# Split, double-buffered tail for the last batch's second MLP layer, with a fused scale-and-add on the vector engine

A Trainium2 kernel in raw Bass, reviewed for correctness before it was run.

## The reference

~~~python
import numpy as np
import jax
import jax.numpy as jnp
def _softmax(x, axis=-1):
    return jax.nn.softmax(x, axis=axis)
def _gelu(x):
    return jax.nn.gelu(x, approximate=True)
def _silu(x):
    return jax.nn.silu(x)
def _sigmoid(x):
    return jax.nn.sigmoid(x)
def _layernorm(x, axis=-1, eps=1e-05):
    m = jnp.mean(x, axis=axis, keepdims=True)
    v = jnp.var(x, axis=axis, keepdims=True)
    return (x - m) / jnp.sqrt(v + eps)
def _scatter_add(tgt, idx, src, axis=0):
    return tgt.at[idx].add(src)
def _segment_sum(src, seg, n):
    return jax.ops.segment_sum(src, seg, n)
kernel_name = 'mk_xattn_ffn_d2_seqx_r8_19fb0f'
def setup_inputs(seed: int=0):
    np.random.seed(seed)
    _w = jnp.asarray
    def _rec_inputs():
        import jax
        import jax.numpy as jnp
        _rk = jax.random.key(seed)
        x = -0.0003929 + 0.9999 * jax.random.normal(jax.random.fold_in(_rk, 1), (16, 128, 256), jnp.float32)
        _lenS = 128 - jax.random.randint(jax.random.fold_in(_rk, 7), (16,), 0, max(1, 128 // 4) + 1, jnp.int32)
        _lenS2 = 128 - jax.random.randint(jax.random.fold_in(_rk, 8), (16,), 0, max(1, 128 // 4) + 1, jnp.int32)
        _ctx_2048P = jax.random.normal(jax.random.fold_in(_rk, 11), (16, 16, 256), jnp.float32)
        _ctx_2048c = jax.random.dirichlet(jax.random.fold_in(_rk, 511), 0.3 * jnp.ones((16,), jnp.float32), (16, 128))
        _ctx_2048t = jnp.einsum('bsk,bkd->bsd', _ctx_2048c, _ctx_2048P)
        _ctx_2048t = _ctx_2048t * jax.lax.rsqrt(jnp.mean(jnp.square(_ctx_2048t)) + 1e-12) * 0.953939
        ctx_2048 = 2.81802e-05 + 1.00001 * (_ctx_2048t + 0.3 * jax.random.normal(jax.random.fold_in(_rk, 611), (16, 128, 256), jnp.float32))
        return (x, ctx_2048)
    x, ctx_2048 = _rec_inputs()
    def _L0_xattn_setup():
        import jax, jax.numpy as jnp
        import numpy as np
        HIDDEN = 256
        NUM_HEADS = 16
        HEAD_DIM = HIDDEN // NUM_HEADS
        CHUNK = 128
        SCALE = HEAD_DIM ** (-0.5)
        def _chunked_causal_attention(q, k, v):
            B, H, S, D = q.shape
            n_chunks = S // CHUNK
            kc = k.reshape(B, H, n_chunks, CHUNK, D).transpose(2, 0, 1, 3, 4)
            vc = v.reshape(B, H, n_chunks, CHUNK, D).transpose(2, 0, 1, 3, 4)
            j0s = jnp.arange(n_chunks) * CHUNK
            q_idx = jnp.arange(S)[:, None]
            k_off = jnp.arange(CHUNK)[None, :]
            out0 = jnp.zeros_like(q)
            m0 = jnp.full((B, H, S, 1), -jnp.inf, dtype=q.dtype)
            s0 = jnp.zeros((B, H, S, 1), dtype=q.dtype)
            def step(carry, inputs):
                out, m, s = carry
                kj, vj, j0 = inputs
                scores = jnp.einsum('bhqd,bhkd->bhqk', q, kj) * SCALE
                causal = j0 + k_off > q_idx
                scores = jnp.where(causal[None, None], -jnp.inf, scores)
                chunk_max = scores.max(axis=-1, keepdims=True)
                new_m = jnp.maximum(m, chunk_max)
                exp_old = jnp.exp(m - new_m)
                exp_c = jnp.exp(scores - new_m)
                new_s = s * exp_old + exp_c.sum(axis=-1, keepdims=True)
                out = out * (s / new_s) * exp_old + jnp.einsum('bhqk,bhkd->bhqd', exp_c / new_s, vj)
                return ((out, new_m, new_s), None)
            (out, _, _), _ = jax.lax.scan(step, (out0, m0, s0), (kc, vc, j0s))
            return out
        key = jax.random.key(seed)
        kq, kk, kv = jax.random.split(key, 3)
        B, S = (2, 512)
        return {'query': jax.random.normal(kq, (B, S, HIDDEN), dtype=jnp.float32), 'key': jax.random.normal(kk, (B, S, HIDDEN), dtype=jnp.float32), 'value': jax.random.normal(kv, (B, S, HIDDEN), dtype=jnp.float32)}
    _L0_xattn_all = _L0_xattn_setup()
    _L0_xattn_in = {k: v for k, v in _L0_xattn_all.items() if k in ()}
    del _L0_xattn_all
    def _L0_ffn_setup():
        import jax, jax.numpy as jnp
        import numpy as np
        B, S, D_IN, D_OUT, E, R = (4, 256, 256, 256, 8, 16)
        SCALING = 32.0 / 16.0
        key = jax.random.key(seed)
        ks = jax.random.split(key, 7)
        return {'x': jax.random.normal(ks[0], (B, S, D_IN), jnp.float32), 'base_w': jax.random.normal(ks[1], (D_OUT, D_IN), jnp.float32) * 0.02, 'base_b': jax.random.normal(ks[2], (D_OUT,), jnp.float32) * 0.02, 'router_w': jax.random.normal(ks[3], (E, D_IN), jnp.float32) * 0.02, 'router_b': jax.random.normal(ks[4], (E,), jnp.float32) * 0.02, 'lora_A': jax.random.normal(ks[5], (E, D_IN, R), jnp.float32) * 0.02, 'lora_B': jax.random.normal(ks[6], (E, R, D_OUT), jnp.float32) * 0.02}
    _L0_ffn_all = _L0_ffn_setup()
    _L0_ffn_in = {k: v for k, v in _L0_ffn_all.items() if k in ('base_w', 'base_b', 'router_w', 'router_b', 'lora_A', 'lora_B')}
    del _L0_ffn_all
    def _L1_xattn_setup():
        import jax, jax.numpy as jnp
        import numpy as np
        N_HEAD = 8
        key = jax.random.key(seed)
        k1, k2, k3 = jax.random.split(key, 3)
        B, D, L = (4, 128, 256)
        q = jax.random.normal(k1, (B, D, L), dtype=jnp.float32)
        k = jax.random.normal(k2, (B, D, L), dtype=jnp.float32)
        v = jax.random.normal(k3, (B, D, L), dtype=jnp.float32)
        gamma = jnp.ones((), dtype=jnp.float32)
        return {'q': q, 'k': k, 'v': v, 'gamma': gamma}
    _L1_xattn_all = _L1_xattn_setup()
    _L1_xattn_in = {k: v for k, v in _L1_xattn_all.items() if k in ('gamma',)}
    del _L1_xattn_all
    def _L1_ffn_setup():
        import jax, jax.numpy as jnp
        import numpy as np
        DIM = 256
        HIDDEN = 1024
        EPS = 1e-06
        def rms_norm(x, gamma):
            var = jnp.mean(x * x, axis=-1, keepdims=True)
            return x * jax.lax.rsqrt(var + EPS) * gamma
        def activation_quant(x):
            scale = 127.0 / jnp.maximum(jnp.max(jnp.abs(x), axis=-1, keepdims=True), 1e-05)
            return jnp.clip(jnp.round(x * scale), -128.0, 127.0) / scale
        def weight_quant(w):
            scale = 1.0 / jnp.maximum(jnp.mean(jnp.abs(w)), 1e-05)
            return jnp.clip(jnp.round(w * scale), -1.0, 1.0) / scale
        def bit_linear(x, w):
            xq = x + jax.lax.stop_gradient(activation_quant(x) - x)
            wq = w + jax.lax.stop_gradient(weight_quant(w) - w)
            return jnp.einsum('bsi,oi->bso', xq, wq)
        key = jax.random.key(seed)
        k_x, k_w1, k_w2 = jax.random.split(key, 3)
        x = jax.random.normal(k_x, (4, 256, DIM), dtype=jnp.float32)
        b1 = 1.0 / np.sqrt(DIM)
        b2 = 1.0 / np.sqrt(HIDDEN)
        w1 = jax.random.uniform(k_w1, (HIDDEN, DIM), dtype=jnp.float32, minval=-b1, maxval=b1)
        w2 = jax.random.uniform(k_w2, (DIM, HIDDEN), dtype=jnp.float32, minval=-b2, maxval=b2)
        gamma = jnp.ones((DIM,), dtype=jnp.float32)
        return {'x': x, 'w1': w1, 'w2': w2, 'gamma': gamma}
    _L1_ffn_all = _L1_ffn_setup()
    _L1_ffn_in = {k: v for k, v in _L1_ffn_all.items() if k in ('w1', 'w2', 'gamma')}
    del _L1_ffn_all
    return {'x': x, 'ctx_2048': ctx_2048, 'L0_ffn_base_w': _L0_ffn_in['base_w'], 'L0_ffn_base_b': _L0_ffn_in['base_b'], 'L0_ffn_router_w': _L0_ffn_in['router_w'], 'L0_ffn_router_b': _L0_ffn_in['router_b'], 'L0_ffn_lora_A': _L0_ffn_in['lora_A'], 'L0_ffn_lora_B': _L0_ffn_in['lora_B'], 'L1_xattn_gamma': _L1_xattn_in['gamma'], 'L1_ffn_w1': _L1_ffn_in['w1'], 'L1_ffn_w2': _L1_ffn_in['w2'], 'L1_ffn_gamma': _L1_ffn_in['gamma']}
def reference(x, ctx_2048, L0_ffn_base_w, L0_ffn_base_b, L0_ffn_router_w, L0_ffn_router_b, L0_ffn_lora_A, L0_ffn_lora_B, L1_xattn_gamma, L1_ffn_w1, L1_ffn_w2, L1_ffn_gamma):
    import jax
    import jax.numpy as jnp
    def _L0_xattn_ref(query, key, value):
        import jax, jax.numpy as jnp
        import numpy as np
        HIDDEN = 256
        NUM_HEADS = 16
        HEAD_DIM = HIDDEN // NUM_HEADS
        CHUNK = 128
        SCALE = HEAD_DIM ** (-0.5)
        def _chunked_causal_attention(q, k, v):
            B, H, S, D = q.shape
            n_chunks = S // CHUNK
            kc = k.reshape(B, H, n_chunks, CHUNK, D).transpose(2, 0, 1, 3, 4)
            vc = v.reshape(B, H, n_chunks, CHUNK, D).transpose(2, 0, 1, 3, 4)
            j0s = jnp.arange(n_chunks) * CHUNK
            q_idx = jnp.arange(S)[:, None]
            k_off = jnp.arange(CHUNK)[None, :]
            out0 = jnp.zeros_like(q)
            m0 = jnp.full((B, H, S, 1), -jnp.inf, dtype=q.dtype)
            s0 = jnp.zeros((B, H, S, 1), dtype=q.dtype)
            def step(carry, inputs):
                out, m, s = carry
                kj, vj, j0 = inputs
                scores = jnp.einsum('bhqd,bhkd->bhqk', q, kj) * SCALE
                causal = j0 + k_off > q_idx
                scores = jnp.where(causal[None, None], -jnp.inf, scores)
                chunk_max = scores.max(axis=-1, keepdims=True)
                new_m = jnp.maximum(m, chunk_max)
                exp_old = jnp.exp(m - new_m)
                exp_c = jnp.exp(scores - new_m)
                new_s = s * exp_old + exp_c.sum(axis=-1, keepdims=True)
                out = out * (s / new_s) * exp_old + jnp.einsum('bhqk,bhkd->bhqd', exp_c / new_s, vj)
                return ((out, new_m, new_s), None)
            (out, _, _), _ = jax.lax.scan(step, (out0, m0, s0), (kc, vc, j0s))
            return out
        B, S, _ = query.shape
        q = query.reshape(B, S, NUM_HEADS, HEAD_DIM).transpose(0, 2, 1, 3)
        k = key.reshape(B, S, NUM_HEADS, HEAD_DIM).transpose(0, 2, 1, 3)
        v = value.reshape(B, S, NUM_HEADS, HEAD_DIM).transpose(0, 2, 1, 3)
        out = _chunked_causal_attention(q, k, v)
        return out.transpose(0, 2, 1, 3).reshape(B, S, HIDDEN)
    def _L0_ffn_ref(x, base_w, base_b, router_w, router_b, lora_A, lora_B):
        import jax, jax.numpy as jnp
        import numpy as np
        B, S, D_IN, D_OUT, E, R = (4, 256, 256, 256, 8, 16)
        SCALING = 32.0 / 16.0
        b, s, d_in = x.shape
        n = b * s
        e = lora_A.shape[0]
        d_out = lora_B.shape[-1]
        result = jnp.einsum('bsd,od->bso', x, base_w) + base_b
        logits = jnp.einsum('bsd,ed->bse', x, router_w) + router_b
        probs = jax.nn.softmax(logits.astype(jnp.float32), axis=-1)
        top_vals, top_idx = jax.lax.top_k(probs, 2)
        top_vals = top_vals / jnp.sum(top_vals, axis=-1, keepdims=True)
        top_vals = top_vals.astype(x.dtype)
        flat_idx = top_idx.reshape(n, 2)
        flat_val = top_vals.reshape(n, 2)
        gate = jnp.zeros((n, e), x.dtype).at[jnp.arange(n)[:, None], flat_idx].set(flat_val)
        xf = x.reshape(n, d_in)
        mid = jnp.einsum('nd,edr->ner', xf, lora_A)
        mid = mid * gate[:, :, None]
        lora_out = jnp.einsum('ner,erd->nd', mid, lora_B)
        return result + SCALING * lora_out.reshape(b, s, d_out)
    def _L1_xattn_ref(q, k, v, gamma):
        import jax, jax.numpy as jnp
        import numpy as np
        N_HEAD = 8
        B, Dq, Lq = q.shape
        Dv, Lk = (v.shape[-2], v.shape[-1])
        h = N_HEAD
        dq = Dq // h
        dv = Dv // h
        qh = q.reshape(B, h, dq, Lq)
        kh = k.reshape(B, h, dq, Lk)
        vh = v.reshape(B, h, dv, Lk)
        scale = 1.0 / jnp.sqrt(jnp.asarray(dq, dtype=q.dtype))
        qk = jnp.einsum('bhdq,bhdl->bhql', qh, kh) * scale
        sm = jax.nn.softmax(qk, axis=-1)
        ret = jnp.einsum('bhql,bhdl->bhdq', sm, vh)
        ret = ret.reshape(B, Dv, Lq)
        return gamma * ret
    def _L1_ffn_ref(x, w1, w2, gamma):
        import jax, jax.numpy as jnp
        import numpy as np
        DIM = 256
        HIDDEN = 1024
        EPS = 1e-06
        def rms_norm(x, gamma):
            var = jnp.mean(x * x, axis=-1, keepdims=True)
            return x * jax.lax.rsqrt(var + EPS) * gamma
        def activation_quant(x):
            scale = 127.0 / jnp.maximum(jnp.max(jnp.abs(x), axis=-1, keepdims=True), 1e-05)
            return jnp.clip(jnp.round(x * scale), -128.0, 127.0) / scale
        def weight_quant(w):
            scale = 1.0 / jnp.maximum(jnp.mean(jnp.abs(w)), 1e-05)
            return jnp.clip(jnp.round(w * scale), -1.0, 1.0) / scale
        def bit_linear(x, w):
            xq = x + jax.lax.stop_gradient(activation_quant(x) - x)
            wq = w + jax.lax.stop_gradient(weight_quant(w) - w)
            return jnp.einsum('bsi,oi->bso', xq, wq)
        h = bit_linear(rms_norm(x, gamma), w1)
        h = jax.nn.gelu(h, approximate=False)
        return bit_linear(h, w2)
    x = x + _L0_xattn_ref(_layernorm(x, axis=-1), ctx_2048, ctx_2048)
    x = x + _L0_ffn_ref(_layernorm(x, axis=-1), L0_ffn_base_w, L0_ffn_base_b, L0_ffn_router_w, L0_ffn_router_b, L0_ffn_lora_A, L0_ffn_lora_B)
    x = x + _L1_xattn_ref(_layernorm(x, axis=-1), ctx_2048, ctx_2048, L1_xattn_gamma)
    x = x + _L1_ffn_ref(_layernorm(x, axis=-1), L1_ffn_w1, L1_ffn_w2, L1_ffn_gamma)
    return x
_drawn_inputs = setup_inputs
def setup_inputs(seed=0):
    import zlib
    import numpy as np
    out = dict(_drawn_inputs(seed))
    spreads = {'L1_ffn_gamma': (1.0, 0.6)}
    factors = {'L0_ffn_base_b': 2.681, 'L0_ffn_router_w': 2.673, 'L0_ffn_router_b': 8.0}
    for name, (base, spread) in spreads.items():
        noise = np.random.default_rng([zlib.crc32(name.encode()), seed]).standard_normal(out[name].shape)
        drawn = base * np.exp(spread * noise) if base else spread * noise
        out[name] = jnp.asarray(drawn.astype(out[name].dtype))
    for name, factor in factors.items():
        out[name] = (out[name] * factor).astype(out[name].dtype)
    return out
~~~

## The kernel before

This version passed the check below.

Parts that the change does not touch are left out, as marked.

~~~python
from contextlib import ExitStack
import concourse.bass as bass
from concourse import mybir
F32 = mybir.dt.float32
BF16 = mybir.dt.bfloat16
U32 = mybir.dt.uint32
I32 = mybir.dt.int32
ALU = mybir.AluOpType
ACT = mybir.ActivationFunctionType
AX = mybir.AxisListType
NB = 16
P = 128
D = 256
DH = 16
H0 = D // DH
H1 = P // DH
FT = D // P
R = 32
I = P // R
HALF = I // 2
E = R // DH
BANK = 512
BANKS = 8
NE = 8
ER = 128
NFF = D + ER + NE
HID = 1024
HT = HID // P
G = 4
LN_EPS = 1e-5
RMS_EPS = 1e-6
QEPS = 1e-5
SCALE = DH ** -0.5
MASKED = -1e30
ROUND = 12582912.0
LORA_SCALE = 2.0
X_GROUPS = ((0, 1), (1, 2), (2, 4), (4, 6), (6, 10), (10, NB))
KV_BUFS = 3
# ... lines 39 to 42 left out
Q_BUFS = 2
U_BUFS = 2
UZ_BUFS = 2
XN_BUFS = 4
XR_BUFS = 3
XT_BUFS = 16
HID_BUFS = 7
CONSTS = 15
TURNS = 3
# ... lines 52 to 62 left out
def program(nc, x, kv, w_ff, base_b, router_b, lora_b, attn_gamma, w1, w2, mlp_gamma, out):
    with ExitStack() as ctx:
        def sb(name, shape, dt=F32):
            return ctx.enter_context(nc.sbuf_tensor(name, shape, dt))
        def bank(name, shape, dt=F32):
            return ctx.enter_context(nc.psum_tensor(name, shape, dt))
        def sem(name):
            return ctx.enter_context(nc.semaphore(name))
# ... lines 71 to 154 left out
        gated_t = sb("gated_t", [ER, P])
        stats3 = sb("stats3", [P, NB, 6])
        mv3 = sb("mv3", [P, NB, 2])
        rms_in = sb("rms_in", [P, NB])
        rms = sb("rms", [P, NB])
        xn = sb("xn", [P, XN_BUFS, D])
        amax = sb("amax", [P, NB, 2])
        amax_c = sb("amax_c", [P, NB, 2])
        arec = sb("arec", [P, NB])
        qscale = sb("qscale", [P, NB, 2])
        dequant = sb("dequant", [P, NB, 2])
        xr = sb("xr", [P, XR_BUFS, D])
        xq = sb("xq", [P, XR_BUFS, D], BF16)
        xq_t = sb("xq_t", [P, XT_BUFS, FT, P], BF16)
        hr = sb("hr", [P, HID])
        hq = sb("hq", [P, HID], BF16)
        hq_t = sb("hq_t", [P, HT, P], BF16)
        y = sb("y", [P, 2, D])
        u1_kept = nc.dram_tensor("u1_kept", [NB, P, H1 // G, D], F32, kind="Internal").ap()
        rz1_kept = nc.dram_tensor("rz1_kept", [NB, P, DH], F32, kind="Internal").ap()
        ps = bank("ps", [P, BANKS, BANK])
        def wide(at):
            return ps[:, at:at + HALF, :]
        def bf16(at):
            return ps[:, at, :].bitcast(BF16)
        def tiles_bf16(at):
            return bf16(at).rearrange("p (n q) -> p n q", q=P)
        consts_ready = sem("consts_ready")
        masks_zeroed = sem("masks_zeroed")
        weights_in = sem("weights_in")
        mlp_weights_in = [sem(f"mlp_weights_in{n}") for n in range(2)]
        x_landed = [sem(f"x_landed{n}") for n in range(len(X_GROUPS))]
        kv_landed = [sem(f"kv_landed{n}") for n in range(KV_BUFS)]
        k0_zeroed = sem("k0_zeroed")
        keep_ready = sem("keep_ready")
        k1_placed = sem("k1_placed")
        k0_landed = [sem(f"k0_landed{n}") for n in range(K0_BUFS)]
# ... lines 192 to 267 left out
        amax_in_done = sem("amax_in_done")
        amax_in_kept = sem("amax_in_kept")
        scale_in_step = sem("scale_in_step")
        dequant_in_done = sem("dequant_in_done")
        xr_done = sem("xr_done")
        xq_done = sem("xq_done")
        xq_turned = sem("xq_turned")
        xq_copied = sem("xq_copied")
        hid_ready = [sem(f"hid_ready{n}") for n in range(2)]
        gelu_done = [sem(f"gelu_done{n}") for n in range(2)]
        amax_hid_done = sem("amax_hid_done")
        amax_hid_kept = sem("amax_hid_kept")
        scale_hid_done = sem("scale_hid_done")
        dequant_hid_done = sem("dequant_hid_done")
        hr_done = sem("hr_done")
        hq_done = sem("hq_done")
        hq_turned = sem("hq_turned")
        hq_copied = sem("hq_copied")
        y_ready = sem("y_ready")
        y_scaled = sem("y_scaled")
        y_done = sem("y_done")
        stored = sem("stored")
        held = {}
        block = ctx.enter_context(nc.Block())
        def stream(b):
            return xs[:, b * D:(b + 1) * D]
        @block.sync
        def _(sp):
            def load_x(n):
                first, end = X_GROUPS[n]
                sp.dma_start(xs[:, first * D:end * D].rearrange("p (b d) -> p b d", d=D),
                             x[first:end].rearrange("b p d -> p b d")).then_inc(x_landed[n], 16)
            def load_kv(b):
                if b >= KV_BUFS:
                    sp.wait_ge(v0_placed, b - KV_BUFS + 1)
                    sp.wait_ge(v1_placed, b - KV_BUFS + 1)
                    sp.wait_ge(k1_placed, b - KV_BUFS + 1)
                sp.dma_start(kv_in[:, b % KV_BUFS, :, :], kv[b]).then_inc(kv_landed[b % KV_BUFS], 16)
            def load_k0(b):
                n = b % K0_BUFS
                if b < K0_BUFS:
                    sp.wait_ge(k0_zeroed, b + 1)
                else:
                    for h in range(2):
                        sp.wait_ge(st0_ready[h], (b - K0_BUFS + 1) * HALF)
                heads = kv[b, :, 0, :].rearrange("(i e d) l -> e i d l", e=E, d=DH)
                for e in range(E):
                    sp.dma_start(k0[e:P:E, n, e, :, :].rearrange("p f l -> p (f l)"), heads[e]).then_inc(k0_landed[n], 16)
            def load_constant(dst, src):
                sp.dma_start(dst, src).then_inc(weights_in, 16)
            def load_weight(n):
                tile, source = ((w1_sb, w1), (w2_sb, w2))[n]
                rows, half = source.rearrange("(k p) n -> p k n", p=P), D * HID // P // 2
                for m in range(2):
                    kept = tile[:, m * half:(m + 1) * half].rearrange("p (k n) -> p k n", n=source.shape[1])
                    count = kept.shape[1]
                    sp.dma_start(kept, rows[:, m * count:(m + 1) * count, :]).then_inc(mlp_weights_in[n], 16)
            def save_u1(b):
                sp.wait_ge(u1_copied, b + 1)
                if b >= TURNS:
                    sp.wait_ge(a1_done, b - TURNS + 1)
                sp.dma_start(u1_kept[b], u1[:, b % U_BUFS, :, :]).then_inc(u1_saved[b % TURNS], 16)
            def close_z1(b):
                sp.wait_ge(u1_saved[b % TURNS], landed(b))
                if b >= UZ_BUFS:
                    sp.wait_ge(rz1_done, b - UZ_BUFS + 1)
                heads = u1_kept[b].rearrange("(j z d) g q -> z g j d q", z=2, d=DH)
                for g in range(H1 // G):
                    sp.dma_start(z1[g * G * DH:(g + 1) * G * DH, b % UZ_BUFS, :],
                                 heads[1, g, :, 0, :].rearrange("j (n c) -> j n c", c=DH)).then_inc(z1_closed[b % TURNS], 16)
            def close_u1(b):
                sp.wait_ge(u1_saved[b % TURNS], landed(b))
                if b >= UZ_BUFS:
                    sp.wait_ge(a1_done, b - UZ_BUFS + 1)
                heads = u1_kept[b].rearrange("(j z d) g q -> z g j d q", z=2, d=DH)
                for g in range(H1 // G):
                    sp.dma_start(uz1[g * G * DH:(g + 1) * G * DH, b % UZ_BUFS, :],
                                 heads[0, g]).then_inc(u1_closed[b % TURNS], 16)
            def save_rz1(b):
                sp.wait_ge(rz1_done, b + 1)
                sp.dma_start(rz1_kept[b], rz1[:, b % UZ_BUFS, :]).then_inc(rz1_saved[b % TURNS], 16)
            def spread_rz1(b):
                sp.wait_ge(rz1_saved[b % TURNS], landed(b))
                if b >= UZ_BUFS:
                    sp.wait_ge(a1_done, b - UZ_BUFS + 1)
                heads = rz1_kept[b].rearrange("(h n) c -> h (n c)", h=H1)
                sp.dma_start(rz1_all[:, b % UZ_BUFS, :],
                             heads.unsqueeze(1).broadcast_to([H1, DH, D])).then_inc(rz1_spread[b % TURNS], 16)
            def store_out(b):
                sp.wait_ge(y_done, b + 1)
                sp.dma_start(out[b], stream(b)).then_inc(stored, 16)
            def load_constants():
                load_constant(base_b_all[:, :], base_b.partition_broadcast(P))
                load_constant(wff_sb[:, :, :], w_ff.rearrange("(k p) n -> p k n", p=P))
                load_constant(router_b_all[:, :], router_b.partition_broadcast(P))
                load_constant(lora_b_sb[:, :], lora_b)
                load_constant(attn_gamma_all[:, :], attn_gamma.partition_broadcast(P))
                load_constant(mlp_gamma_all[:, :], mlp_gamma.partition_broadcast(P))
            load_x(0)
            load_x(1)
            load_x(2)
            load_k0(0)
            load_x(3)
            load_k0(1)
            load_k0(2)
            load_constants()
            load_x(4)
            load_kv(0)
# ... lines 376 to 504 left out
        def _(pool):
# ... lines 506 to 924 left out
            keep_amax_in(15)
            add_output(8)
            dequant_in(15)
            dequant_hid(11)
            keep_amax_hid(12)
            dequant_hid(12)
            add_output(9)
            keep_amax_hid(13)
            dequant_hid(13)
            add_output(10)
            keep_amax_hid(14)
            dequant_hid(14)
            add_output(11)
            keep_amax_hid(15)
            add_output(12)
            dequant_hid(15)
            add_output(13)
            add_output(14)
            add_output(15)
        @block.tensor
        def _(pe):
            def claim(*banks):
                waits = [w for n in banks for w in held.get(n, ())]
                for n, (release, value) in enumerate(waits):
                    if (release, value) not in waits[:n]:
                        pe.wait_ge(release, value)
            def hold(banks, *releases):
                for n in banks:
                    held[n] = releases
            def turn_q0(b, at):
                if b == 0:
                    pe.wait_ge(consts_ready, CONSTS)
                pe.wait_ge(norm0_done, b + 1)
                claim(at)
                for f in range(FT):
                    last = pe.transpose(ps[:, at, f * P:(f + 1) * P], xh0[:, f * P:(f + 1) * P], ident[:, :])
                last.then_inc(q0_turned, 1)
                hold((at,), (q0_copied, b + 1))
            def together(*streams):
# ... lines 964 to 971 left out
            def scores0(b, h, at):
# ... lines 973 to 985 left out
                for f in range(FT):
                    for m in range(HALF):
# ... lines 988 to 992 left out
                        if f == FT - 1:
                            last.then_inc(s0_ready[h], 1)
                            hold((at, at + 1), (max0_done[h], b + 1))
                    yield D
            def turn_max0(b, at):
                pe.wait_ge(max0_step, b * 2 + 2)
                claim(at)
                for c in range(FT * E):
                    last = pe.transpose(tiles_bf16(at)[:, c, :], max0_split[:, c, :, :].rearrange("p i r -> p (i r)"), ident_bf[:, :])
                last.then_inc(max0_turned, 1)
                hold((at,), (max0_copied, b + 1))
            def scores0_t(b, h, at):
# ... lines 1005 to 1062 left out
            def pv0(b, h, at):
# ... lines 1064 to 1067 left out
                for f in range(FT):
                    g = f * 2 + h
                    for j in range(G):
                        m, e = j // E, j % E
                        last = pe.matmul(ps[R * j:R * (j + 1), at, g * P:(g + 1) * P], v0[:, b % V0_BUFS, g * G + j, :],
                                         p0[:, b % 2, h * HALF + m, f, e, :], start=True, stop=True, skip_group_check=True)
                last.then_inc(pv0_done[h], 1)
                hold((at,), (u0_copied, b + 1))
            def pv1(b, h, at):
# ... lines 1077 to 1079 left out
                for k in range(FT):
                    pe.wait_ge(exp1_done[k][h], b + 1)
                    for j in range(G):
                        m, e = j // E, j % E
                        last = pe.matmul(ps[R * j:R * (j + 1), at, h * D:(h + 1) * D], v1[:, b % V1_BUFS, k * H1 + h * G + j, :],
                                         p1[:, k, h * HALF + m, e, :], start=(k == 0), stop=(k == FT - 1),
                                         skip_group_check=True)
                last.then_inc(pv1_done[h], 1)
                hold((at,), (u1_copied, b + 1))
            def turn_u0(b, at):
                pe.wait_ge(u0_copied, b + 1)
                claim(at)
                for g in range(H0 // G):
                    last = pe.transpose(ps[:, at, g * P:(g + 1) * P], u0[:, g, :], ident[:, :])
                last.then_inc(ut0_turned, 1)
                hold((at,), (a0_done, b + 1))
            def turn_xh1(b, at):
                pe.wait_ge(xh1_ready, b + 1)
                claim(at)
                for f in range(FT):
                    last = pe.transpose(ps[:, at, f * P:(f + 1) * P], xh1[:, f * P:(f + 1) * P], ident[:, :])
                last.then_inc(xh1_turned, 1)
                hold((at,), (xh1_copied, b + 1))
            def weight_total(at):
# ... lines 1104 to 1108 left out
            def ff(b, at):
# ... lines 1110 to 1113 left out
                for f in range(FT):
                    last = pe.matmul(ps[:, at, 0:NFF], xh1_t[:, f, :], wff_sb[:, f, :], start=(f == 0), stop=(f == FT - 1),
                                     skip_group_check=True)
                last.then_inc(ff_ready, 1)
                hold((at,), (moe_done, b + 1))
            def turn_gated(b, at):
# ... lines 1120 to 1127 left out
            def turn_in(b, at):
                pe.wait_ge(xq_done, b + 1)
                claim(at)
                for f in range(FT):
                    last = pe.transpose(tiles_bf16(at)[:, f, :], xq[:, b % XR_BUFS, f * P:(f + 1) * P], ident_bf[:, :])
                last.then_inc(xq_turned, 1)
                hold((at,), (xq_copied, b + 1))
            def up(b, n, at):
# ... lines 1136 to 1139 left out
                for f in range(FT):
                    last = pe.matmul(ps[:, at, :], xq_t[:, b % XT_BUFS, f, :], w1_q[:, f, n * BANK:(n + 1) * BANK],
                                     start=(f == 0), stop=(f == FT - 1))
                last.then_inc(hid_ready[n], 1)
                hold((at,), (gelu_done[n], b + 1))
            def turn_hid(b, at):
                pe.wait_ge(hq_done, b + 1)
                claim(at)
                for k in range(HT):
                    last = pe.transpose(tiles_bf16(at)[:, k, :], hq[:, k * P:(k + 1) * P], ident_bf[:, :])
                last.then_inc(hq_turned, 1)
                hold((at,), (hq_copied, b + 1))
            def down(b, at):
                pe.wait_ge(hq_copied, b + 1)
                claim(at)
                for k in range(HT):
                    last = pe.matmul(ps[:, at, 0:D], hq_t[:, k, :], w2_q[:, k, :], start=(k == 0), stop=(k == HT - 1))
                last.then_inc(y_ready, 1)
                hold((at,), (y_scaled, b + 1))
            turn_q0(0, 7)
            together(scores0(0, 0, 0), scores0(0, 1, 2))
            turn_q0(1, 7)
            turn_max0(0, 7)
            together(scores0(1, 0, 0), scores0(1, 1, 2))
            together(scores0_t(0, 1, 4))
            together(scores0_t(0, 0, 0))
            turn_q0(2, 7)
            turn_max0(1, 7)
            together(scores0(2, 0, 0), scores0(2, 1, 2))
            together(scores0_t(1, 1, 4))
            pv0(0, 0, 7)
            pv0(0, 1, 7)
            together(scores0_t(1, 0, 0))
            turn_u0(0, 7)
            turn_max0(2, 6)
            turn_q0(3, 5)
            together(scores0_t(2, 1, 0), scores0_t(2, 0, 2))
            pv0(1, 0, 7)
# ... lines 1178 to 1539 left out
            turn_in(14, 4)
            up(12, 1, 7)
            down(9, 5)
            up(14, 0, 6)
            turn_hid(10, 7)
            up(13, 1, 4)
            down(10, 7)
            up(14, 1, 5)
            turn_hid(11, 4)
            turn_in(15, 6)
            down(11, 4)
            turn_hid(12, 7)
            up(15, 0, 6)
            up(15, 1, 5)
            down(12, 7)
            turn_hid(13, 6)
            down(13, 7)
            turn_hid(14, 6)
            down(14, 7)
            turn_hid(15, 6)
            down(15, 7)
        @block.scalar
        def _(act):
            def normalise(out_, in_, scale, shift):
                return act.activation(out_, in_, ACT.Identity, scale=scale, bias=shift)
            def norm0(b):
                group = next(n for n, (_, end) in enumerate(X_GROUPS) if b < end)
                act.wait_ge(rstd0_step, group * 4 + 4)
                act.wait_ge(q0_turned, b)
                turns = xh0[:, :].rearrange("p (t d e) -> p t e d", e=E, d=DH)
                normalise(turns, stream(b).rearrange("p (t e d) -> p t e d", e=E, d=DH), rstd0[:, b:b + 1],
                          shift0[:, b:b + 1]).then_inc(norm0_done, 1)
            def copy_q0(b, at):
                act.wait_ge(q0_turned, b + 1)
                if b >= Q_BUFS:
                    for h in range(2):
                        act.wait_ge(st0_ready[h], (b - Q_BUFS + 1) * HALF)
                act.copy(q0[:, b % Q_BUFS, :, :].rearrange("p f q -> p (f q)"), ps[:, at, 0:D]).then_inc(q0_copied, 1)
            def copy_max0(b, at):
                act.wait_ge(max0_turned, b + 1)
                for h in range(2):
                    act.wait_ge(st0_ready[h], b * HALF)
                act.copy(max0_t[:, :, :].rearrange("p c q -> p (c q)"), bf16(at)[:, 0:BANK]).then_inc(max0_copied, 1)
            def exp0(b, h, at):
                if b >= 2:
                    act.wait_ge(pv0_done[h], b - 1)
                act.wait_ge(st0_ready[h], (b + 1) * HALF)
                act.activation(p0[:, b % 2, h * HALF:(h + 1) * HALF, :, :, :].rearrange("p i f e q -> p (i f e q)"),
                               wide(at).rearrange("p m c -> p (m c)"), ACT.Exp, scale=SCALE).then_inc(exp0_done[h], 1)
            def copy_u0(b, at):
                for h in range(2):
# ... lines 1591 to 1601 left out
            def exp2(b):
                act.wait_ge(top_done, b + 1)
                act.wait_ge(gate1_step, b * 2)
                act.wait_ge(pick2_done, b)
                act.activation(e2[:, :], top[:, 0:1], ACT.Exp, scale=-1.0, bias=top[:, 1:2]).then_inc(e2_ready, 1)
            def copy_gated(b, at):
                act.wait_ge(gated_turned, b + 1)
                act.wait_ge(lora_done, b)
                act.copy(gated_t[:, :], ps[:, at, 0:P]).then_inc(gated_copied, 1)
            def norm2(b):
                act.wait_ge(rstd2_step, b * 3 + 3)
                if b >= Q_BUFS:
                    for k in range(FT):
                        for h in range(2):
                            act.wait_ge(st1_ready[k][h], (b - Q_BUFS + 1) * HALF)
                normalise(q1[:, b % Q_BUFS, :], stream(b), rstd2[:, :], shift2[:, :]).then_inc(norm2_done, 1)
            def copy_max1(b, at):
                act.wait_ge(max1_turned, b + 1)
                for k in range(FT):
                    for h in range(2):
                        act.wait_ge(st1_ready[k][h], b * HALF)
                act.copy(max1_t[:, :, :, :].rearrange("p e f q -> p (e f q)"), bf16(at)[:, 0:BANK]).then_inc(max1_copied, 1)
            def exp1(b, k, h, at):
                act.wait_ge(pv1_done[h], b)
                act.wait_ge(st1_ready[k][h], (b + 1) * HALF)
                act.activation(p1[:, k, h * HALF:(h + 1) * HALF, :, :].rearrange("p i e q -> p (i e q)"),
                               wide(at).rearrange("p m c -> p (m c)"), ACT.Exp, scale=SCALE).then_inc(exp1_done[k][h], 1)
            def copy_u1(b, at):
                for h in range(2):
# ... lines 1631 to 1634 left out
            def round_weight(n):
                w = (w1_sb, w2_sb)[n]
                act.wait_ge(w_step, 5)
                act.activation(w[:, :], w[:, :], ACT.Identity, scale=w_scale[:, n:n + 1],
                               bias=round_all[:, :]).then_inc(w_rounded, 1)
            def round_in(b):
                act.wait_ge(scale_in_step, b * 2 + 2)
# ... lines 1642 to 1644 left out
                act.activation(xr[:, b % XR_BUFS, :], xn[:, b % XN_BUFS, :], ACT.Identity, scale=qscale[:, b, 0:1],
                               bias=round_all[:, :]).then_inc(xr_done, 1)
            def copy_in(b, at):
                act.wait_ge(xq_turned, b + 1)
                if b >= XT_BUFS:
                    for n in range(2):
                        act.wait_ge(hid_ready[n], b - XT_BUFS + 1)
                act.copy(xq_t[:, b % XT_BUFS, :, :].rearrange("p f q -> p (f q)"), bf16(at)[:, 0:D]).then_inc(xq_copied, 1)
            def gelu(b, n, at):
                act.wait_ge(hid_ready[n], b + 1)
                act.wait_ge(dequant_in_done, b + 1)
                if b >= HID_BUFS:
                    act.wait_ge(hr_done, b - HID_BUFS + 1)
                    act.wait_ge(amax_hid_done, b - HID_BUFS + 1)
                act.activation(hid[:, b % HID_BUFS, n * BANK:(n + 1) * BANK], ps[:, at, :], ACT.Gelu,
                               scale=dequant[:, b, 0:1]).then_inc(gelu_done[n], 1)
            def round_hid(b):
                act.wait_ge(scale_hid_done, b + 1)
                if b >= 1:
                    act.wait_ge(hq_done, b)
                act.activation(hr[:, :], hid[:, b % HID_BUFS, :], ACT.Identity, scale=qscale[:, b, 1:2],
                               bias=round_all[:, :]).then_inc(hr_done, 1)
            def scale_output(b, at):
                act.wait_ge(y_ready, b + 1)
                act.wait_ge(dequant_hid_done, b + 1)
                if b >= 2:
                    act.wait_ge(y_done, b - 1)
                act.activation(y[:, b % 2, :], ps[:, at, 0:D], ACT.Identity, scale=dequant[:, b, 1:2]).then_inc(y_scaled, 1)
            def warm_up():
                act.wait_ge(masks_zeroed, 1)
                act.activation(warm[:, :], warm[:, :], ACT.Exp)
            warm_up()
            norm0(0)
            copy_q0(0, 7)
            norm0(1)
            copy_q0(1, 7)
            norm0(2)
            copy_max0(0, 7)
            exp0(0, 1, 4)
            exp0(0, 0, 0)
            copy_q0(2, 7)
# ... lines 1686 to 2024 left out
            gelu(13, 0, 6)
            copy_in(14, 4)
            gelu(12, 1, 7)
            round_in(15)
            round_hid(11)
            gelu(13, 1, 4)
            scale_output(9, 5)
            gelu(14, 0, 6)
            round_hid(12)
            gelu(14, 1, 5)
            scale_output(10, 7)
            copy_in(15, 6)
            round_hid(13)
            scale_output(11, 4)
            gelu(15, 0, 6)
            gelu(15, 1, 5)
            round_hid(14)
            scale_output(12, 7)
            round_hid(15)
            scale_output(13, 7)
            scale_output(14, 7)
            scale_output(15, 7)
        @block.vector
        def _(dve):
            def stats0_group(n):
                first, end = X_GROUPS[n]
                dve.wait_ge(x_landed[n], 16)
                for b in range(first, end):
                    dve.bn_stats(stats0[:, b, :], stream(b)).then_inc(stats0_done, 1)
                for b in range(first, end):
                    dve.wait_ge(stats0_done, b + 1)
                    dve.bn_aggr(mv0[:, b, :], stats0[:, b, :]).then_inc(mv0_done, 1)
            def maxima0(b, h, at):
                dve.wait_ge(max0_step, b * 2)
                dve.wait_ge(s0_ready[h], (b + 1) * HALF)
                dve.tensor_reduce(max0[:, h * HALF:(h + 1) * HALF, :].rearrange("p i c -> p (i c)"),
                                  wide(at).rearrange("p m (c k) -> p (m c) k", k=P), AX.X, ALU.max,
                                  negate=True).then_inc(max0_done[h], 1)
            def maxima1(b, f, h, at):
                dve.wait_ge(max1_step, b * 2)
# ... lines 2065 to 2071 left out
            def a0_(b, at):
                dve.wait_ge(rz0_done, b + 1)
                dve.wait_ge(x1_done, b)
                dve.tensor_tensor(a0[:, :].rearrange("p (h d) -> p h d", d=DH),
                                  ps[:, at, :].rearrange("p (h w) -> p h w", h=H0)[:, :, 0:DH],
                                  rz0[:, :].unsqueeze(2).broadcast_to([P, H0, DH]), ALU.mult).then_inc(a0_done, 1)
            def stats1_(b):
                dve.wait_ge(x1_done, b + 1)
# ... lines 2080 to 2084 left out
            def logits_(b, at):
                dve.wait_ge(ff_ready, b + 1)
                dve.tensor_tensor(logits[:, :], ps[:, at, D + ER:NFF], router_b_all[:, :], ALU.add).then_inc(logits_done, 1)
            def top_(b):
                dve.wait_ge(logits_done, b + 1)
                dve.wait_ge(e2_ready, b)
                dve.max(top[:, :], logits[:, :]).then_inc(top_done, 1)
            def index(b):
                dve.wait_ge(top_done, b + 1)
                dve.wait_ge(index_f_done, b)
                dve.max_index(top_i[:, :], top[:, :], logits[:, :]).then_inc(index_done, 1)
            def gate1_(b):
                step = Steps(dve, gate1_step, b * 2)
                dve.wait_ge(e2_ready, b + 1)
                step.done(dve.tensor_scalar(esum[:, :], e2[:, :], 1.0, 1.0 / LORA_SCALE, ALU.add, ALU.mult)).wait()
                step.done(dve.reciprocal(gate1[:, :], esum[:, :]))
            def pick1_(b):
                dve.wait_ge(index_f_done, b + 1)
                dve.wait_ge(gates_done, b)
                if b == 0:
                    dve.wait_ge(consts_ready, CONSTS)
                dve.tensor_scalar(pick1[:, :], iota8[:, :], top_if[:, 0:1], 1.0, ALU.is_equal, ALU.mult).then_inc(pick1_done, 1)
            def pick2_(b):
                dve.wait_ge(index_f_done, b + 1)
                dve.wait_ge(e2_ready, b + 1)
                dve.wait_ge(gates_done, b)
                dve.tensor_scalar(pick2[:, :], iota8[:, :], top_if[:, 1:2], e2[:, :], ALU.is_equal, ALU.mult).then_inc(pick2_done, 1)
            def gates_(b):
                dve.wait_ge(pick1_done, b + 1)
                dve.wait_ge(pick2_done, b + 1)
                dve.tensor_tensor(gates[:, :], pick1[:, :], pick2[:, :], ALU.add).then_inc(gates_done, 1)
            def gated_(b, at):
                dve.wait_ge(gates_done, b + 1)
                dve.wait_ge(gate1_step, b * 2 + 2)
                dve.wait_ge(gated_turned, b)
                dve.scalar_tensor_tensor(out=gated[:, :].rearrange("p (e r) -> p e r", e=NE),
                                         in0=ps[:, at, D:D + ER].rearrange("p (e r) -> p e r", e=NE),
                                         scalar=gate1[:, :],
                                         in1=gates[:, :].unsqueeze(2).broadcast_to([P, NE, ER // NE]),
                                         op0=ALU.mult, op1=ALU.mult).then_inc(gated_done, 1)
            def moe_out(b, at):
                dve.wait_ge(lora_done, b + 1)
                dve.wait_ge(x1b_done, b + 1)
                dve.tensor_tensor(stream(b), ps[:, at, 0:D], x1b[:, :], ALU.add).then_inc(moe_done, 1)
            def stats2_(b):
                dve.wait_ge(moe_done, b + 1)
                dve.bn_stats(stats2[:, :], stream(b)).then_inc(stats2_done, 1)
            def mv2_(b):
                dve.wait_ge(stats2_done, b + 1)
# ... lines 2134 to 2140 left out
            def out_(b):
                dve.wait_ge(a1_done, b + 1)
                dve.wait_ge(norm2_done, b + 1)
                here = stream(b)
                dve.tensor_tensor(here, a1[:, :], here, ALU.add).then_inc(out_done, 1)
            def weight_sum(n):
                dve.wait_ge(mlp_weights_in[n], 32)
                dve.tensor_reduce(w_sum[:, n:n + 1], (w1_sb, w2_sb)[n][:, :], AX.X, ALU.add,
                                  apply_absolute_value=True).then_inc(w_step, 1)
            def weight_scales(at):
                step = Steps(dve, w_step, 2)
                dve.wait_ge(w_total, 1)
                step.done(dve.tensor_scalar(w_mean[:, :], ps[:, at, 0:2], 1.0 / (D * HID), QEPS, ALU.mult, ALU.max)).wait()
                step.done(dve.reciprocal(w_scale[:, :], w_mean[:, :]))
                step.done(dve.memset(round_all[:, :], ROUND))
            def clip_weight(n):
# ... lines 2157 to 2159 left out
                dve.wait_ge(w_rounded, n + 1)
                step.done(dve.tensor_scalar(flat, w[:, :], ROUND, 1.0, ALU.subtract, ALU.min)).wait()
                step.done(dve.tensor_scalar(flat, flat, -1.0, None, ALU.max))
            def stats3_(b):
                dve.wait_ge(out_done, b + 1)
                dve.bn_stats(stats3[:, b, :], stream(b)).then_inc(stats3_done, 1)
            def mv3_(b):
                dve.wait_ge(stats3_done, b + 1)
                dve.bn_aggr(mv3[:, b, :], stats3[:, b, :]).then_inc(mv3_done, 1)
            def xn_(b):
# ... lines 2170 to 2174 left out
                dve.scalar_tensor_tensor(out=xn[:, b % XN_BUFS, :], in0=stream(b), scalar=mv3[:, b, 0:1], in1=mlp_gamma_all[:, :],
                                         op0=ALU.subtract, op1=ALU.mult).then_inc(xn_done, 1)
            def amax_in(b):
                dve.wait_ge(xn_done, b + 1)
# ... lines 2179 to 2190 left out
            def quant_in(b):
                dve.wait_ge(xr_done, b + 1)
                if b >= XR_BUFS:
                    dve.wait_ge(xq_turned, b - XR_BUFS + 1)
                n = b % XR_BUFS
                dve.tensor_scalar(xq[:, n, :], xr[:, n, :], ROUND, 127.0, ALU.subtract, ALU.min).then_inc(xq_done, 1)
            def scale_hid(b):
                dve.wait_ge(amax_hid_kept, b + 1)
                dve.reciprocal(qscale[:, b, 1:2], amax_c[:, b, 1:2]).then_inc(scale_hid_done, 1)
            def quant_hid(b):
                dve.wait_ge(hr_done, b + 1)
                if b >= 1:
                    dve.wait_ge(hq_turned, b)
                dve.tensor_scalar(hq[:, :], hr[:, :], ROUND, 127.0, ALU.subtract, ALU.min).then_inc(hq_done, 1)
            def copy_hid(b, at):
                dve.wait_ge(hq_turned, b + 1)
                if b >= 1:
                    dve.wait_ge(y_ready, b)
                dve.tensor_scalar(hq_t[:, :, :], tiles_bf16(at), -128.0, None, ALU.max).then_inc(hq_copied, 1)
            def zero_masks():
                dve.memset(warm[:, :], 0.0).then_inc(masks_zeroed, 1)
                for tile in (ident, ident_bf, ident_rows, mask_rows):
                    dve.memset(tile[:], 0.0).then_inc(masks_zeroed, 1)
            def zero_k0(n):
                dve.memset(k0[:, n, :, :, :], 0.0).then_inc(k0_zeroed, 1)
            def keeps():
                dve.wait_ge(consts_ready, CONSTS)
                dve.tensor_reduce(keep[:, :], ident[:, :].rearrange("p (i e d) -> p e i d", e=E, d=DH), AX.XY,
                                  ALU.add).then_inc(keep_ready, 1)
            def place_k1(b):
                n = b % K1_BUFS
                dve.wait_ge(kv_landed[b % KV_BUFS], (b // KV_BUFS + 1) * 16)
                if b == 0:
                    dve.wait_ge(keep_ready, 1)
                if b >= K1_BUFS:
                    for k in range(FT):
                        for h in range(2):
                            dve.wait_ge(st1_ready[k][h], (b - K1_BUFS + 1) * HALF)
                dve.tensor_tensor(k1[:, n, :, :], kv_in[:, b % KV_BUFS, 1, :].unsqueeze(1).broadcast_to([P, E, D]),
                                  keep[:, :].unsqueeze(2).broadcast_to([P, E, D]), ALU.mult).then_inc(k1_placed, 1)
            def zero_splits(n):
                if n == 0:
# ... lines 2233 to 2782 left out
            quant_hid(10)
            amax_hid(12)
            copy_hid(10, 7)
            scale_hid(12)
            quant_hid(11)
            amax_hid(13)
            quant_in(15)
            copy_hid(11, 4)
            scale_hid(13)
            quant_hid(12)
            amax_hid(14)
            copy_hid(12, 7)
            scale_hid(14)
            quant_hid(13)
            amax_hid(15)
            copy_hid(13, 6)
            scale_hid(15)
            quant_hid(14)
            copy_hid(14, 6)
            quant_hid(15)
            copy_hid(15, 6)
def kernel(**inputs):
    import numpy as np
    import concourse.bacc as bacc
    from concourse.bass_utils import run_bass_kernel_spmd
    a = {k: np.asarray(v) for k, v in inputs.items()}
    c = a["ctx_2048"]
    turned = c.reshape(NB, P, FT, P).transpose(0, 3, 2, 1).reshape(NB, P, D)
    lora_a = a["L0_ffn_lora_A"].transpose(1, 0, 2).reshape(D, ER)
    arrays = {
        "x": a["x"],
        "kv": np.stack([turned, c], axis=2),
        "w_ff": np.concatenate([a["L0_ffn_base_w"].T, lora_a, a["L0_ffn_router_w"].T], axis=1),
        "base_b": a["L0_ffn_base_b"],
        "router_b": a["L0_ffn_router_b"],
        "lora_b": a["L0_ffn_lora_B"].reshape(ER, D),
        "attn_gamma": a["L1_xattn_gamma"].reshape(1),
        "w1": a["L1_ffn_w1"].T,
        "w2": a["L1_ffn_w2"].T,
# ... lines 2822 to 2825 left out
    for name, v in arrays.items():
        arrays[name] = v = np.ascontiguousarray(v)
        aps[name] = nc.dram_tensor(f"in_{name}", v.shape, mybir.dt.from_np(v.dtype), kind="ExternalInput").ap()
    out = nc.dram_tensor("out", (NB, P, D), F32, kind="ExternalOutput").ap()
# ... lines 2830 to 2833 left out
~~~

## The change

The last batch has no later work to hide behind, so its rounding, quantising, transposing and copying run in two 512-column halves, each with its own slot. The halves flow through the scalar, vector and tensor engines as a short pipeline into one accumulated product in bank 6. The vector engine then applies the dequant scale and the residual add straight from PSUM into the stream, replacing `scale_output(15, 7)` and `add_output(15)`. The final store waits on a new semaphore, `y_last_done`.

~~~diff
--- before.py
+++ after.py
@@ -169,8 +169,11 @@
         hr = sb("hr", [P, HID])
         hq = sb("hq", [P, HID], BF16)
         hq_t = sb("hq_t", [P, HT, P], BF16)
         y = sb("y", [P, 2, D])
+        hr_last = sb("hr_last", [P, 2, BANK])
+        hq_last = sb("hq_last", [P, 2, BANK], BF16)
+        hq_last_t = sb("hq_last_t", [P, 2, HT // 2, P], BF16)
         u1_kept = nc.dram_tensor("u1_kept", [NB, P, H1 // G, D], F32, kind="Internal").ap()
         rz1_kept = nc.dram_tensor("rz1_kept", [NB, P, DH], F32, kind="Internal").ap()
         ps = bank("ps", [P, BANKS, BANK])
         def wide(at):
@@ -282,8 +285,13 @@
         hr_done = sem("hr_done")
         hq_done = sem("hq_done")
         hq_turned = sem("hq_turned")
         hq_copied = sem("hq_copied")
+        hr_last_done = sem("hr_last_done")
+        hq_last_done = sem("hq_last_done")
+        hq_last_turned = sem("hq_last_turned")
+        hq_last_copied = sem("hq_last_copied")
+        y_last_done = sem("y_last_done")
         y_ready = sem("y_ready")
         y_scaled = sem("y_scaled")
         y_done = sem("y_done")
         stored = sem("stored")
@@ -353,9 +361,12 @@
                 heads = rz1_kept[b].rearrange("(h n) c -> h (n c)", h=H1)
                 sp.dma_start(rz1_all[:, b % UZ_BUFS, :],
                              heads.unsqueeze(1).broadcast_to([H1, DH, D])).then_inc(rz1_spread[b % TURNS], 16)
             def store_out(b):
-                sp.wait_ge(y_done, b + 1)
+                if b == NB - 1:
+                    sp.wait_ge(y_last_done, 1)
+                else:
+                    sp.wait_ge(y_done, b + 1)
                 sp.dma_start(out[b], stream(b)).then_inc(stored, 16)
             def load_constants():
                 load_constant(base_b_all[:, :], base_b.partition_broadcast(P))
                 load_constant(wff_sb[:, :, :], w_ff.rearrange("(k p) n -> p k n", p=P))
@@ -939,9 +950,8 @@
             add_output(12)
             dequant_hid(15)
             add_output(13)
             add_output(14)
-            add_output(15)
         @block.tensor
         def _(pe):
             def claim(*banks):
                 waits = [w for n in banks for w in held.get(n, ())]
@@ -1155,8 +1165,24 @@
                 for k in range(HT):
                     last = pe.matmul(ps[:, at, 0:D], hq_t[:, k, :], w2_q[:, k, :], start=(k == 0), stop=(k == HT - 1))
                 last.then_inc(y_ready, 1)
                 hold((at,), (y_scaled, b + 1))
+            def turn_last(n, at):
+                pe.wait_ge(hq_last_done, n + 1)
+                claim(at)
+                for k in range(HT // 2):
+                    last = pe.transpose(tiles_bf16(at)[:, k, :], hq_last[:, n, k * P:(k + 1) * P], ident_bf[:, :])
+                last.then_inc(hq_last_turned, 1)
+                hold((at,), (hq_last_copied, n + 1))
+            def down_last(at):
+                claim(at)
+                for n in range(2):
+                    pe.wait_ge(hq_last_copied, n + 1)
+                    for k in range(HT // 2):
+                        last = pe.matmul(ps[:, at, 0:D], hq_last_t[:, n, k, :], w2_q[:, n * HT // 2 + k, :],
+                                         start=(n == 0 and k == 0), stop=(n == 1 and k == HT // 2 - 1))
+                last.then_inc(y_ready, 1)
+                hold((at,), (y_last_done, 1))
             turn_q0(0, 7)
             together(scores0(0, 0, 0), scores0(0, 1, 2))
             turn_q0(1, 7)
             turn_max0(0, 7)
@@ -1554,11 +1580,12 @@
             down(12, 7)
             turn_hid(13, 6)
             down(13, 7)
             turn_hid(14, 6)
+            turn_last(0, 4)
+            turn_last(1, 5)
             down(14, 7)
-            turn_hid(15, 6)
-            down(15, 7)
+            down_last(6)
         @block.scalar
         def _(act):
             def normalise(out_, in_, scale, shift):
                 return act.activation(out_, in_, ACT.Identity, scale=scale, bias=shift)
@@ -1663,8 +1690,13 @@
                 if b >= 1:
                     act.wait_ge(hq_done, b)
                 act.activation(hr[:, :], hid[:, b % HID_BUFS, :], ACT.Identity, scale=qscale[:, b, 1:2],
                                bias=round_all[:, :]).then_inc(hr_done, 1)
+            def round_last(n):
+                b = NB - 1
+                act.wait_ge(scale_hid_done, b + 1)
+                act.activation(hr_last[:, n, :], hid[:, b % HID_BUFS, n * BANK:(n + 1) * BANK], ACT.Identity,
+                               scale=qscale[:, b, 1:2], bias=round_all[:, :]).then_inc(hr_last_done, 1)
             def scale_output(b, at):
                 act.wait_ge(y_ready, b + 1)
                 act.wait_ge(dequant_hid_done, b + 1)
                 if b >= 2:
@@ -2039,12 +2071,12 @@
             gelu(15, 0, 6)
             gelu(15, 1, 5)
             round_hid(14)
             scale_output(12, 7)
-            round_hid(15)
+            round_last(0)
+            round_last(1)
             scale_output(13, 7)
             scale_output(14, 7)
-            scale_output(15, 7)
         @block.vector
         def _(dve):
             def stats0_group(n):
                 first, end = X_GROUPS[n]
@@ -2206,8 +2238,21 @@
                 dve.wait_ge(hq_turned, b + 1)
                 if b >= 1:
                     dve.wait_ge(y_ready, b)
                 dve.tensor_scalar(hq_t[:, :, :], tiles_bf16(at), -128.0, None, ALU.max).then_inc(hq_copied, 1)
+            def quant_last(n):
+                dve.wait_ge(hr_last_done, n + 1)
+                dve.tensor_scalar(hq_last[:, n, :], hr_last[:, n, :], ROUND, 127.0, ALU.subtract, ALU.min).then_inc(hq_last_done, 1)
+            def copy_last(n, at):
+                dve.wait_ge(hq_last_turned, n + 1)
+                dve.tensor_scalar(hq_last_t[:, n, :, :], tiles_bf16(at)[:, 0:HT // 2, :], -128.0, None,
+                                  ALU.max).then_inc(hq_last_copied, 1)
+            def add_last(at):
+                dve.wait_ge(y_ready, NB)
+                dve.wait_ge(dequant_hid_done, NB)
+                here = stream(NB - 1)
+                dve.scalar_tensor_tensor(here, ps[:, at, 0:D], dequant[:, NB - 1, 1:2], here, ALU.mult,
+                                         ALU.add).then_inc(y_last_done, 1)
             def zero_masks():
                 dve.memset(warm[:, :], 0.0).then_inc(masks_zeroed, 1)
                 for tile in (ident, ident_bf, ident_rows, mask_rows):
                     dve.memset(tile[:], 0.0).then_inc(masks_zeroed, 1)
@@ -2797,11 +2842,14 @@
             amax_hid(15)
             copy_hid(13, 6)
             scale_hid(15)
             quant_hid(14)
+            quant_last(0)
+            quant_last(1)
             copy_hid(14, 6)
-            quant_hid(15)
-            copy_hid(15, 6)
+            copy_last(0, 4)
+            copy_last(1, 5)
+            add_last(6)
 def kernel(**inputs):
     import numpy as np
     import concourse.bacc as bacc
     from concourse.bass_utils import run_bass_kernel_spmd
~~~

## The check

The check is the build for the chip, then a run in the instruction-level simulator with its race detector on. The run must end, and the outputs must be finite and agree with the reference within bounds. The ways it can end:

A. it passes
B. a data race: two accesses to the same memory (SBUF, PSUM or DRAM) that nothing orders, a PSUM bank conflict among them
C. a semaphore race: a wait that different increments can meet, or an increment or clear that is not ordered with a wait and can change what the wait sees
D. deadlock or hang: instructions wait on each other for ever, whether the build finds the cycle, the simulator stops, or the run times out
E. NaN or inf turns up in an output or on the way
F. wrong values: finite, but they differ from the reference by more than the check allows
G. a read of memory that was never written or still holds another tile's data, or an access out of bounds
H. the build refuses the kernel: no space, an operand or instruction that the hardware rules do not allow, or a check of the builder such as low-precision accumulation
I. the chip stops the program with an error

## The review, before the run

**PSUM banks (highest risk)**
- Bank 4: the last holder before `turn_last(0, 4)` is `down(11, 4)`, which leaves `(y_scaled, 12)`. `scale_output(11, 4)` gives that count earlier in the scalar stream. Safe.
- Bank 5: the last holder is `up(15, 1, 5)`, leaving `(gelu_done[1], 16)`. Its only reader is `gelu(15, 1, 5)`. Safe.
- Bank 6: the holders run `up(15,0)`, `turn_hid(13)`, `turn_hid(14)`. `down_last(6)` claims `(hq_copied, 15)`, so `copy_hid(14, 6)` has finished reading. `add_last` reads after `y_ready` reaches 16.
- Bank 7: `down(14, 7)` needs `y_scaled` 14 from `scale_output(13, 7)`, which is still present.
- The group in bank 6 starts only at `n == 0 and k == 0` and stops at `n == 1`, `k == 3`. The tensor engine issues nothing else between, so no other start clears its bits.

**Counts**
- `y_ready`: `down(0..14)` gives 15 and `down_last` gives 16, so `wait_ge(y_ready, NB)` is met only by the last product.
- `y_scaled` and `y_done` now stop at 15. The largest visible waits are 15 on `y_done` (`store_out(14)`) and 14 on `y_scaled` in `claim`; pool `add_output(14)` presumably needs 15. `store_out(15)` uses `y_last_done`.
- `hr_done`, `hq_done`, `hq_turned` and `hq_copied` stop at 15. The visible calls that needed 16 are gone.
- Each new semaphore has one incrementing engine and is waited at 1 or 2 in issue order.

**Deadlock trace**
- Vector blocks in `quant_last(0)` before `copy_hid(14, 6)`. It needs `round_last(0)`, which sits behind `scale_output(12, 7)`.
- That needs `y_ready` 13 from `down(12, 7)`, fed by `copy_hid(12, 7)` earlier on vector. It also needs `y_done` 11 from pool `add_output(10)`.
- `round_last` needs `scale_hid_done` 16. `scale_hid(15)` precedes `quant_hid(14)` on vector, and its input `keep_amax_hid(15)` sits behind `add_output(11)`, which is satisfied.
- The tensor engine waits in `turn_last` for `hq_last_done`, with nothing outstanding that the scalar or vector engine needs first. `turn_hid(14, 6)` is already issued, so `copy_hid(14, 6)` proceeds and `down(14, 7)` follows. No cycle.

**SBUF ordering**
- `hr_last`, `hq_last` and `hq_last_t` are each written once per half and never reused. The chain is `hr_last_done`, `hq_last_done`, `hq_last_turned`, `hq_last_copied`.
- `hid` slot 15 % 7 = 1: `scale_hid_done` 16 follows `amax_hid(15)`, hence both gelu halves. No later gelu overwrites it.
- `stream(15)`: `out_`, `stats3_` and `xn_` all precede the quantised data through semaphores, so the in-place write is ordered after them. The store follows `y_last_done`.
- `dequant[:, 15, 1:2]` is covered by `wait_ge(dequant_hid_done, NB)`. Pool reaches `dequant_hid(15)` after `add_output(12)`, which needs only `scale_output(12)`.

**Layout and numerics**
- Half n covers hidden columns 512n to 512n+511, which are weight tiles 4n to 4n+3. `n * HT // 2 + k` gives 0..3, then 4..7.
- `tiles_bf16(at)[:, 0:HT // 2, :]` reads exactly the four tiles written.
- The scale still comes from the full-row maximum. Rounding and both clips are unchanged, and the fused multiply-add uses the same fp32 operands as before.

**Operands**
- `add_last` has one PSUM tensor, one SBUF tensor and a [P,1] scalar, the operand placement of `gated_`. This respects the Trainium skill's PSUM page, which allows one PSUM tensor input. The positional order matches the keyword order used elsewhere.

**Least trusted place**
- SBUF space. The additions cost 4 + 2 + 2 = 8 KiB per partition. The visible tiles, plus guesses for hidden buffer counts, come to roughly 190 KiB, so about 198 KiB against the roughly 208 KiB usable in the Trainium skill's SBUF page. It should fit, but some declarations are hidden. Five more semaphores should also fit.

Chances: A 87%, B 3%, C 1%, D 2%, E 0.5%, F 1%, G 0.5%, H 4.5%, I 0.5%.

Forecast: A

## The result

The version passed the check. It also gave the right result on a Trainium2 chip.

## Which parts matter

Each of these was run through the same check:

- the change without its part at lines 2210 to 2803 (from `def zero_masks():`) of the kernel before: deadlocked ("DeadlockException: Deadlock detected! / simulate(): machine quiescent with 6 timeline(s) still parked — deadlock: /   core 0 I-1700: parked on SemWait { wait: SyncWait { sync_type: semaphore, id: 251, ant_name: Some("y_scaled"), wait_mode: sem_ge_imm, wait_value: Some(15), wait_reg: None }, receive_overhead_ns: 35 }")

## Why

The version passed the check and was right on a chip. What follows is the ordering that accounts for it; the slips named are reasoned, not run, unless a run is cited.

**Engine order in the tail.** The tensor engine issues `turn_hid(14, 6)`, `turn_last(0, 4)`, `turn_last(1, 5)`, `down(14, 7)`, `down_last(6)`. The scalar engine issues `scale_output(12, 7)`, both `round_last` calls, then `scale_output(13, 7)` and `scale_output(14, 7)`. The vector engine issues `quant_hid(14)`, both `quant_last` calls, `copy_hid(14, 6)`, both `copy_last` calls, `add_last(6)`.

`turn_last(0, 4)` waits on `hq_last_done`, which comes from `quant_last(0)`, which waits on `round_last(0)`. That call sits behind `scale_output(12, 7)`, whose product `down(12, 7)` was issued earlier. No link points forward to something the waiter blocks.

Had `round_last` stood after `scale_output(14, 7)`, that call would wait for `down(14, 7)`. On the tensor engine `down(14, 7)` stands behind `turn_last(0, 4)`, which would be waiting for `round_last(0)`: a cycle.

**The run with a part left out.** The span from line 2210 to 2803 reaches the vector call list, so that run kept `quant_hid(15)` and `copy_hid(15, 6)` and called no `quant_last`. It deadlocked with a timeline parked on `y_scaled` at 15.

The code accounts for this. `hq_last_done` is never raised, so the tensor engine stops at `turn_last(0, 4)`, ahead of `down(14, 7)`. `scale_output(14, 7)` then lacks `y_ready` 15 and never raises `y_scaled` to 15. `quant_hid(15)` also waits for `hr_done` 16, which `round_hid(15)` no longer supplies.

The parked instruction is most likely in the pool's `add_output(14)`, whose body is left out above. No visible `claim` reaches 15. The run shows that the vector part of the change cannot be dropped while the other engines' changes stay.

**Counts.** `y_ready` reaches 15 after `down(14, 7)` and 16 after `down_last(6)`, so `dve.wait_ge(y_ready, NB)` means the last product. `y_scaled` and `y_done` stop at 15. `store_out` therefore switches to `sp.wait_ge(y_last_done, 1)`; leaving it at `y_done` 16 would hang.

**Banks.** Bank 4 was held with `(y_scaled, 12)` by `down(11, 4)`, and bank 5 with `(gelu_done[1], 16)` by `up(15, 1, 5)`. Bank 6 is claimed by `down_last` after `(hq_copied, 15)`, so `copy_hid(14, 6)` has read it first.

Eight matmuls accumulate there under `start=(n == 0 and k == 0)`. A plain `start=(k == 0)` would restart the sum at the second half and lose the first.

**Values.** `n * HT // 2 + k` evaluates to 4n + k, matching columns 512n onward of `hid`. The scale is still the whole-row one: `round_last` reads the same `qscale[:, b, 1:2]` as `round_hid` did, after waiting for `scale_hid_done` 16. `add_last` waits for `dequant_hid_done` 16 before it reads the scale.

**Not settled.** The other changed parts were not left out one at a time. The exact SBUF total is not shown, only that the build accepted it. Nothing shows whether the tail became faster.

## On a chip

The chip run gave the right result, so no correctness question about this version on Trainium2 is known to remain open for the inputs run. The PSUM page of the Trainium skill says that two engines in one bank and quadrant at once raise an error on the chip; the code guards against this with `claim` and the waits on `y_ready` and `hq_last_turned`. Nothing shown covers other inputs or speed.

## The review in hindsight

The forecast was right, and its deadlock trace holds. It started at the place where the vector engine now waits earlier than before, "Vector blocks in `quant_last(0)` before `copy_hid(14, 6)`", and followed each producer back to a call already issued. The run with the vector part left out agrees with that trace: without `quant_last`, the tensor engine cannot get past `turn_last(0, 4)` to `down(14, 7)`.

The count bullet said that `add_output(14)` "presumably needs 15". That fits the parked wait on `y_scaled` at 15 in that run, though the body of `add_output` is left out above, so the match is an inference.

The SBUF figure of "roughly 190 KiB" included guesses for hidden buffer counts and was marked as such. The build accepted the kernel, but that does not confirm the number. The 8 KiB added is countable from the lines shown; the total is not.

## What to carry to other kernels

When the last trip of a loop is moved onto its own semaphores, list the final value of each old semaphore and check every wait that used to need the last increment. Then write each engine's tail in code order and trace each new wait back to a call that its producer has already passed. Such a change must reach all the engines that take part in it together: here, leaving the vector calls as they were deadlocked the kernel, with one timeline parked on `y_scaled` at 15, the count of the preceding trip.
